# A change to a kernel

A Trainium2 kernel in Tile for eight cores. Each change is traced through the code before it is run; then its result is given, and at the end why.

## The inputs

From the reference program:

~~~python
kernel_name = 'mk_xattn_ffn_d1_seqx_r8_43a415'
~~~

The reference program's inputs, by name, type and shape, before any split over the cores:

~~~text
x: bfloat16 [128, 64, 128]
ctx_1024: bfloat16 [128, 64, 128]
L0_xattn_Wq: bfloat16 [128, 128]
L0_xattn_bq: bfloat16 [128]
L0_xattn_Wk: bfloat16 [128, 128]
L0_xattn_bk: bfloat16 [128]
L0_xattn_Wv: bfloat16 [128, 128]
L0_xattn_bv: bfloat16 [128]
L0_xattn_Wo: bfloat16 [128, 128]
L0_xattn_bo: bfloat16 [128]
L0_ffn_Wr: bfloat16 [8, 128]
L0_ffn_br: bfloat16 [8]
L0_ffn_W1: bfloat16 [8, 512, 128]
L0_ffn_b1: bfloat16 [8, 512]
L0_ffn_W2: bfloat16 [8, 128, 512]
L0_ffn_b2: bfloat16 [8, 128]
~~~

## The kernel

This version passes the check below.

~~~python
from contextlib import ExitStack
from concourse import bass, mybir
from concourse.masks import make_identity
BF = mybir.dt.bfloat16
F16 = mybir.dt.float16
F32 = mybir.dt.float32
I32 = mybir.dt.int32
ALU = mybir.AluOpType
ACTF = mybir.ActivationFunctionType
AX = mybir.AxisListType
R8 = ("core_a", "core_b", "hbm")
SHIFT = 0.0625
SCALE = float(8 ** -0.5)
NORM_LIMIT = 224.0
FORCE_SLOW = False
def input_shard_spec():
    return {
        "x": (R8, None, None),
        "ctx_1024": (R8, None, None),
        "L0_ffn_W1": (R8, None, None),
        "L0_ffn_b1": (R8, None),
        "L0_ffn_W2": (R8, None, None),
    }
def kernel(tc, ins, outs):
    nc = tc.nc
    V, S, G, P = nc.vector, nc.scalar, nc.gpsimd, nc.tensor
    groups = [list(range(8))]
    with ExitStack() as st:
        const = st.enter_context(tc.tile_pool(name="const", bufs=1))
        work = st.enter_context(tc.tile_pool(name="work", bufs=2))
        ps_s = st.enter_context(tc.tile_pool(name="ps_s", bufs=4, space=bass.MemoryType.PSUM))
        ps_a = st.enter_context(tc.tile_pool(name="ps_a", bufs=2, space=bass.MemoryType.PSUM))
        ps_g = st.enter_context(tc.tile_pool(name="ps_g", bufs=2, space=bass.MemoryType.PSUM))
        def pg(dt=F32, n=512):
            return ps_g.tile([128, n], dt, name="pg", tag="pg")
        def ps1():
            return ps_s.tile([128, 512], F32, name="ps", tag="ps")
        def pa(dt=F32, n=512):
            return ps_a.tile([128, n], dt, name="pa", tag="pa")
        def after(*insts):
            hold = ExitStack()
            for i in insts:
                hold.enter_context(tc.issue_after(i.ins))
            return hold
        S.preload_act_table_set("natural_log_exp_and_others")
        X = const.tile([128, 2, 4, 128], BF, name="X")
        C = const.tile([128, 2, 4, 128], BF, name="C")
        xv = ins["x"][:, :, :].rearrange("b s d -> (b s) d").rearrange("(g b p s) d -> g p b (s d)", g=2, b=2, s=2)
        cv = ins["ctx_1024"][:, :, :].rearrange("b s d -> (b s) d").rearrange("(g b p s) d -> g p b (s d)", g=2, b=2, s=2)
        Wn = const.tile([128, 4, 128], BF, name="Wn")
        W1n = const.tile([128, 4, 128], BF, name="W1n")
        W2n = const.tile([128, 512], BF, name="W2n")
        Wrn = const.tile([8, 128], BF, name="Wrn")
        bq_h = const.tile([128, 1], BF, name="bq_h")
        bv_r = const.tile([128, 128], BF, name="bv_r")
        bo_r = const.tile([128, 128], BF, name="bo_r")
        br_r = const.tile([128, 8], BF, name="br_r")
        b1_r = const.tile([128, 512], BF, name="b1_r")
        b2_r = const.tile([128, 1024], BF, name="b2_r")
        def pair(t, g):
            return t[:, g].rearrange("p (b s) d -> p b (s d)", b=2)
        def every_row(ap, n):
            return ap.unsqueeze(0).to_broadcast([128, n])
        nc.sync.dma_start(out=pair(X, 0), in_=xv[0])
        nc.scalar.dma_start(out=Wn[:, 1], in_=ins["L0_xattn_Wk"][:, :])
        nc.sync.dma_start(out=pair(C, 0), in_=cv[0])
        nc.scalar.dma_start(out=Wn[:, 0], in_=ins["L0_xattn_Wq"][:, :])
        nc.sync.dma_start(out=Wn[:, 2], in_=ins["L0_xattn_Wv"][:, :])
        nc.sync.dma_start(out=bq_h[:], in_=ins["L0_xattn_bq"][:].unsqueeze(1))
        nc.sync.dma_start(out=pair(C, 1), in_=cv[1])
        nc.sync.dma_start(out=pair(X, 1), in_=xv[1])
        nc.sync.dma_start(out=bv_r[:], in_=every_row(ins["L0_xattn_bv"][:], 128))
        nc.sync.dma_start(out=W1n[:], in_=ins["L0_ffn_W1"][0].rearrange("(b f) d -> f b d", f=128))
        nc.sync.dma_start(out=b1_r[:], in_=ins["L0_ffn_b1"][0:1, :].to_broadcast([128, 512]))
        nc.sync.dma_start(out=W2n[:], in_=ins["L0_ffn_W2"][0])
        nc.sync.dma_start(out=Wn[:, 3], in_=ins["L0_xattn_Wo"][:, :])
        nc.sync.dma_start(out=bo_r[:], in_=every_row(ins["L0_xattn_bo"][:], 128))
        nc.sync.dma_start(out=Wrn[:], in_=ins["L0_ffn_Wr"][:, :])
        nc.sync.dma_start(out=br_r[:], in_=every_row(ins["L0_ffn_br"][:], 8))
        nc.sync.dma_start(out=b2_r[:], in_=every_row(ins["L0_ffn_b2"][:, :].rearrange("e d -> (e d)"), 1024))
        ident = const.tile([128, 128], BF, name="ident")
        make_identity(nc, ident[:])
        eps = const.tile([128, 1], F32, name="eps")
        G.memset(eps[:], 1e-5)
        m16 = const.tile([128, 16], F32, name="m16")
        G.memset(m16[:], 1.0)
        G.affine_select(out=m16[:], in_=m16[:], pattern=[[-8, 16]], compare_op=ALU.is_ge, fill=0.0, base=0, channel_multiplier=1)
        G.affine_select(out=m16[:], in_=m16[:], pattern=[[8, 16]], compare_op=ALU.is_ge, fill=0.0, base=7, channel_multiplier=-1)
        m8 = const.tile([128, 8], F32, name="m8")
        G.tensor_tensor(out=m8[:], in0=m16[:, 0:8], in1=m16[:, 8:16], op=ALU.add)
        bq_c = const.tile([128, 1], F32, name="bq_c")
        G.tensor_copy(out=bq_c[:], in_=bq_h[:])
        VaM = const.tile([128, 2, 2112], BF, name="VaM")
        G.memset(VaM[:, 0].bitcast(F32), 0.0)
        hm = const.tile([128, 576], BF, name="hm")
        V.memset(hm[:].bitcast(F32), 0.0)
        def diag(t, b, n):
            a = 8 + 16 * b
            return t[64 * b:64 * b + 64, a:a + 32 * n].rearrange("p (h x) -> p h x", x=32)[:, :, 0:8]
        def window(t, h):
            a = 32 * h + 8 - 8 * (h % 2)
            return t[:, a:a + 32]
        for b in range(2):
            V.memset(diag(hm, b, 16), 1.0)
        ones = const.tile([128, 128], BF, name="ones")
        cap = const.tile([128, 128], BF, name="cap")
        tri = const.tile([128, 128], BF, name="tri")
        ident8 = const.tile([128, 128], BF, name="ident8")
        cen = const.tile([128, 128], BF, name="cen")
        WoP = const.tile([128, 4, 128], BF, name="WoP")
        e128 = const.tile([128, 8], F32, name="e128")
        e128h = const.tile([128, 8], BF, name="e128h")
        d8 = const.tile([128, 8], F32, name="d8")
        iota = const.tile([128, 1024], F16, name="iota")
        pcol = const.tile([128, 8], F32, name="pcol")
        idf16 = const.tile([128, 128], F16, name="idf16")
        idf32 = const.tile([128, 128], F32, name="idf32")
        m16b = const.tile([128, 16], BF, name="m16b")
        wst = const.tile([4, 2], F32, name="wst")
        def late_constants():
            G.memset(ones[:], 1.0)
            G.memset(cap[:], NORM_LIMIT / 128.0)
            G.affine_select(out=tri[:], in_=ones[:], pattern=[[1, 128]], compare_op=ALU.is_ge, fill=0.0, base=-1, channel_multiplier=-1)
            G.tensor_scalar(out=ident8[:], in0=ident[:], scalar1=1.0 / (128.0 * SHIFT), scalar2=None, op0=ALU.mult)
            G.tensor_scalar(out=cen[:], in0=ident[:], scalar1=-1.0 / 128.0, scalar2=None, op0=ALU.add)
            G.memset(WoP[:].bitcast(F32), 0.0)
            G.memset(VaM[:, 1].bitcast(F32), 0.0)
            G.iota(e128[:], pattern=[[128, 8]], base=0, channel_multiplier=0, allow_small_or_imprecise_dtypes=True)
            G.tensor_copy(out=e128h[:], in_=e128[:])
            G.iota(d8[:], pattern=[[-1, 8]], base=8, channel_multiplier=0, allow_small_or_imprecise_dtypes=True)
            G.iota(iota[:], pattern=[[1, 1024]], base=0, channel_multiplier=0, allow_small_or_imprecise_dtypes=True)
            G.iota(pcol[:], pattern=[[128, 8]], base=0, channel_multiplier=1, allow_small_or_imprecise_dtypes=True)
            G.tensor_copy(out=idf16[:], in_=ident[:])
            G.tensor_copy(out=idf32[:], in_=ident[:])
            G.tensor_copy(out=m16b[:], in_=m16[:])
            G.memset(wst[:], 1.0)
            G.memset(smax[:], 0.0)
            G.affine_select(out=wst[:, 0:1], in_=wst[:, 0:1], pattern=[[0, 1]], compare_op=ALU.is_ge, fill=0.0, base=1, channel_multiplier=-1)
            G.affine_select(out=wst[:, 1:2], in_=wst[:, 1:2], pattern=[[0, 1]], compare_op=ALU.is_ge, fill=0.0, base=-2, channel_multiplier=1)
        QT = const.tile([128, 2, 512], BF, name="QT")
        QM = const.tile([128, 2, 8, 512], BF, name="QM")
        KT = const.tile([128, 2, 512], BF, name="KT")
        OT = const.tile([128, 2, 2, 256], BF, name="OT")
        WT = const.tile([128, 3, 128], BF, name="WT")
        WoZ = const.tile([128, 4, 128], BF, name="WoZ")
        WrT = const.tile([128, 8], BF, name="WrT")
        Wmine = const.tile([128, 1024], BF, name="Wmine")
        Wall = const.tile([128, 8, 1024], BF, name="Wall")
        smax = const.tile([128, 2, 4], F32, name="smax")
        def rstd_of(mv, name):
            r = work.tile([128, 4], F32, name=name)
            S.activation(out=r[:], in_=mv[:, :, 1], func=ACTF.Ln, bias=eps[:])
            last = S.activation(out=r[:], in_=r[:], func=ACTF.Exp, scale=-0.5)
            return r, last
        def stats_of(src, name):
            st6 = work.tile([128, 4, 6], F32, name=name + "6")
            mv = work.tile([128, 4, 2], F32, name=name)
            for j in range(4):
                V.bn_stats(out=st6[:, j], in_=src(j))
            for j in range(4):
                V.bn_aggr(out=mv[:, j], in_=st6[:, j])
            return mv
        zero = const.tile([128, 512], BF, name="zero")
        def spin(n):
            ps = ps1()
            for _ in range(n):
                P.matmul(out=ps[:], lhsT=zero[:, 0:128], rhs=zero[:], start=True, stop=True)
        V.memset(zero[:].bitcast(F32), 0.0)
        def weights_a():
            pw = pg(BF)
            for i in (1, 0, 2):
                P.transpose(out=pw[:, i * 128:(i + 1) * 128], in_=Wn[:, i], identity=ident[:])
            return pw
        def weights_a2(pw):
            V.tensor_copy(out=WT[:].rearrange("p a b -> p (a b)"), in_=pw[:, 0:384])
        def perm(ap):
            return ap.rearrange("d (x w p) -> d w x p", x=4, w=4)
        def split(ap):
            return ap.rearrange("d (w x p) -> d w x p", x=4, w=4)
        def kproj_a(g):
            pc = pg(BF)
            for j in range(4):
                P.transpose(out=pc[:, j * 128:(j + 1) * 128], in_=C[:, g, j], identity=ident[:])
            return pc
        def kproj_c(g, pc):
            cT = work.tile([128, 512], BF, name="cT")
            (V.tensor_copy if g else S.copy)(out=split(cT[:]), in_=perm(pc[:]))
            return cT
        def kproj_b(g, cT):
            pk = pg()
            P.matmul(out=pk[:], lhsT=WT[:, 1], rhs=cT[:], start=True, stop=True)
            (V.tensor_copy if g else S.copy)(out=KT[:, g], in_=pk[:])
        def vproj(g, cT):
            pv = pg()
            P.matmul(out=pv[:].rearrange("p (a b) -> p a b", a=4), lhsT=ident[:], rhs=bv_r[:].unsqueeze(1).to_broadcast([128, 4, 128]), start=True, stop=False)
            for w in range(4):
                P.matmul(out=pv[:, w * 128:(w + 1) * 128], lhsT=cT[:, w * 128:(w + 1) * 128], rhs=WT[:, 2], start=False, stop=(w == 3))
            for b in range(2):
                (V.tensor_copy if b else S.copy)(out=diag(VaM[:, g], b, 64), in_=pv[64 * b:64 * b + 64].rearrange("p (h d) -> p h d", d=8))
        def qproj_a(g):
            mv = stats_of(lambda j: X[:, g, j], "mv1")
            r, last = rstd_of(mv, "r1")
            return mv, r, last
        def qproj_b(g, mv, r):
            xn = work.tile([128, 4, 128], BF, name="xn")
            for j in range(4):
                V.tensor_scalar(out=xn[:, j], in0=X[:, g, j], scalar1=mv[:, j, 0:1], scalar2=r[:, j:j + 1], op0=ALU.subtract, op1=ALU.mult)
            px = pg(BF)
            for j in range(4):
                P.transpose(out=px[:, j * 128:(j + 1) * 128], in_=xn[:, j], identity=ident[:])
            xT = work.tile([128, 512], BF, name="xT")
            xcopy = V.tensor_copy(out=split(xT[:]), in_=perm(px[:]))
            return xT, xcopy
        def qproj_c(g, xT):
            pq = pg()
            P.matmul(out=pq[:], lhsT=WT[:, 0], rhs=xT[:], start=True, stop=True)
            qcopy = S.activation(out=QT[:, g], in_=pq[:], func=ACTF.Identity, bias=bq_c[:])
            return qcopy
        def qmask(g):
            last = {}
            for s in range(8):
                if s in (2, 6):
                    last["G"] = G.tensor_scalar(out=QM[:, g, s], in0=QT[:, g], scalar1=m8[:, s:s + 1], scalar2=1.0, op0=ALU.mult, op1=ALU.mult)
                elif s == 4:
                    last["S"] = S.mul(out=QM[:, g, s], in_=QT[:, g], mul=m8[:, s:s + 1])
                else:
                    last["V"] = V.tensor_scalar(out=QM[:, g, s], in0=QT[:, g], scalar1=m8[:, s:s + 1], scalar2=None, op0=ALU.mult)
            return list(last.values())
        sqs = {}
        def guard_squares(g):
            sq = work.tile([128, 2, 512], BF, name="sq")
            G.tensor_tensor(out=sq[:, 0], in0=QT[:, g], in1=QT[:, g], op=ALU.mult)
            G.tensor_tensor(out=sq[:, 1], in0=KT[:, g], in1=KT[:, g], op=ALU.mult)
            sqs[g] = sq
        def guard_stats(g):
            sq = sqs[g]
            pn = pg(F32, 128)
            for a in range(2):
                for j in range(4):
                    P.matmul(out=pn[:, (a * 4 + j) * 16:(a * 4 + j + 1) * 16], lhsT=sq[:, a, j * 128:(j + 1) * 128], rhs=m16b[:], start=True, stop=True)
            V.tensor_reduce(out=smax[:, g, 0:2], in_=pn[:].rearrange("p (a b) -> p a b", a=2), axis=AX.X, op=ALU.max)
        def attn(g, slow=False):
            if slow:
                for s in range(8):
                    V.tensor_scalar(out=QM[:, g, s], in0=KT[:, g], scalar1=m8[:, s:s + 1], scalar2=None, op0=ALU.mult)
            kv = KT[:, g].rearrange("d (i k) -> d i k", i=8)
            qn = QT[:, g].rearrange("d (i k) -> d i k", i=8)
            qv = QM[:, g].rearrange("d s (i q) -> d s i q", i=8)
            pav = [pa(), pa()]
            Es = work.tile([128, 4, 16, 64], BF, name="E", bufs=2)
            def scores(w):
                ps = [ps1(), ps1()]
                for b in range(2):
                    for hf in range(2):
                        rs = slice(64 * hf, 64 * hf + 64)
                        P.matmul(out=ps[hf][64 * b:64 * b + 64], lhsT=(qn if slow else kv)[rs, 2 * w + b], rhs=qv[rs, :, 2 * w + b], start=True, stop=True)
                return ps
            def probs(w, ps):
                E = Es[:, w]
                if not slow:
                    for hf in range(2):
                        S.activation(out=E[:, 8 * hf:8 * hf + 8].rearrange("p h q -> p (h q)"), in_=ps[hf][:], func=ACTF.Exp, scale=SCALE)
                    return
                mx = work.tile([128, 16], F32, name="smx")
                D = work.tile([128, 16, 64], F32, name="D", bufs=1)
                for hf in range(2):
                    hs = slice(8 * hf, 8 * hf + 8)
                    ps3 = ps[hf][:].rearrange("p (s k) -> p s k", k=64)
                    V.tensor_reduce(out=mx[:, hs], in_=ps3, axis=AX.X, op=ALU.max)
                    V.tensor_tensor(out=D[:, hs], in0=ps3, in1=mx[:, hs].unsqueeze(2).to_broadcast([128, 8, 64]), op=ALU.subtract)
                En = work.tile([128, 16, 64], BF, name="En", bufs=1)
                S.activation(out=En[:], in_=D[:], func=ACTF.Exp, scale=SCALE)
                for b in range(2):
                    pt = pg(BF, 1024)
                    bs = slice(64 * b, 64 * b + 64)
                    for h in range(16):
                        P.transpose(out=pt[bs, h * 64:(h + 1) * 64], in_=En[bs, h], identity=ident[bs, bs])
                    V.tensor_copy(out=E[bs].rearrange("p h q -> p (h q)"), in_=pt[bs])
            pend = [scores(0), scores(1)]
            yield
            for w in range(4):
                probs(w, pend.pop(0))
                if w < 2:
                    pend.append(scores(w + 2))
                for x in range(2):
                    for h2 in range(2):
                        for c in range(4):
                            h = 8 * x + 2 * c + h2
                            P.matmul(out=pav[x][32 * c:32 * c + 32, w * 64:(w + 1) * 64], lhsT=window(VaM[:, g, w * 512:], h), rhs=Es[:, w, h], start=(w == 0 and h2 == 0), stop=False)
                if w % 2:
                    u = w // 2
                    for x in range(2):
                        for h2 in range(2):
                            for c in range(4):
                                h = 8 * x + 2 * c + h2
                                P.matmul(out=pav[x][32 * c:32 * c + 32, 256 + u * 128:256 + (u + 1) * 128].rearrange("p (r q) -> p r q", r=2), lhsT=window(hm[:], h), rhs=Es[:, 2 * u:2 * u + 2, h], start=False, stop=(u == 1 and h2 == 1))
                yield
            for x in range(2):
                rec = work.tile([128, 256], F32, name="rec")
                S.activation(out=rec[:], in_=pav[x][:, 256:512], func=ACTF.Ln)
                S.activation(out=rec[:], in_=rec[:], func=ACTF.Exp, scale=-1.0)
                V.tensor_tensor(
                    out=OT[:, g, x].rearrange("d (s w p) -> d w s p", s=2, w=4),
                    in0=pav[x][:, 0:256].rearrange("d (w s p) -> d w s p", s=2, w=4),
                    in1=rec[:].rearrange("d (w s p) -> d w s p", s=2, w=4),
                    op=ALU.mult,
                )
        def x1_matmuls(pz, g, tiles, last):
            n = len(tiles)
            a, b = tiles[0], tiles[-1] + 1
            P.matmul(out=pz[:], lhsT=ident[:], rhs=X[:, g, a:b].rearrange("p j d -> p (j d)"), start=True, stop=False)
            P.matmul(out=pz[:].rearrange("p (a b) -> p a b", a=n), lhsT=ident[:], rhs=bo_r[:].unsqueeze(1).to_broadcast([128, n, 128]), start=False, stop=False)
            for x in range(2):
                for j in tiles:
                    P.matmul(out=pz[:, (j - a) * 128:(j - a + 1) * 128], lhsT=OT[:, g, x, (j % 2) * 128:(j % 2 + 1) * 128], rhs=WoZ[:, 2 * x + j // 2], start=False, stop=(last and x == 1 and j == b - 1))
        def x1_halves(g):
            halves = [pa(F32, 256), pa(F32, 256)]
            for c in range(2):
                x1_matmuls(halves[c], g, [2 * c, 2 * c + 1], False)
            return halves
        def route(g):
            pz = pg()
            x1_matmuls(pz, g, [0, 1, 2, 3], True)
            mv = stats_of(lambda j: pz[:, j * 128:(j + 1) * 128], "mv2")
            r, _ = rstd_of(mv, "r2")
            xn = work.tile([128, 4, 128], BF, name="xn2")
            px = pg(BF)
            for j in range(4):
                V.tensor_scalar(out=xn[:, j], in0=pz[:, j * 128:(j + 1) * 128], scalar1=mv[:, j, 0:1], scalar2=r[:, j:j + 1], op0=ALU.subtract, op1=ALU.mult)
            for j in range(4):
                P.transpose(out=px[:, j * 128:(j + 1) * 128], in_=xn[:, j], identity=ident[:])
            xT = work.tile([128, 512], BF, name="xT2")
            V.tensor_copy(out=xT[:], in_=px[:])
            pl = pg(F32, 32)
            pl3 = pl[:].rearrange("p (j e) -> p j e", j=4)
            P.matmul(out=pl3, lhsT=ident[:], rhs=br_r[:].unsqueeze(1).to_broadcast([128, 4, 8]), start=True, stop=False)
            for j in range(4):
                P.matmul(out=pl3[:, j], lhsT=xT[:, j * 128:(j + 1) * 128], rhs=WrT[:], start=False, stop=(j == 3))
            mx = work.tile([128, 4], F32, name="mx")
            V.tensor_reduce(out=mx[:], in_=pl3, axis=AX.X, op=ALU.max)
            w = work.tile([128, 4, 8], F32, name="w")
            V.tensor_tensor(out=w[:], in0=pl3, in1=mx[:].unsqueeze(2).to_broadcast([128, 4, 8]), op=ALU.is_equal)
            V.tensor_tensor(out=w[:], in0=w[:], in1=d8[:].unsqueeze(1).to_broadcast([128, 4, 8]), op=ALU.mult)
            V.tensor_reduce(out=mx[:], in_=w[:], axis=AX.X, op=ALU.max)
            oh = work.tile([128, 4, 8], BF, name="oh")
            V.tensor_tensor(out=oh[:], in0=w[:], in1=mx[:].unsqueeze(2).to_broadcast([128, 4, 8]), op=ALU.is_equal)
            pr = pg(F32, 40)
            pr3 = pr[:, 0:32].rearrange("p (j e) -> p j e", j=4)
            P.matmul(out=pr3, lhsT=ident[:], rhs=e128h[:].unsqueeze(1).to_broadcast([128, 4, 8]), start=True, stop=False)
            P.matmul(out=pr3, lhsT=tri[:], rhs=oh[:], start=False, stop=False)
            for s in range(1, 4):
                P.matmul(out=pr3[:, s:], lhsT=ones[:], rhs=oh[:, 0:4 - s], start=False, stop=False)
            for j in range(4):
                P.matmul(out=pr[:, 32:40], lhsT=cap[:], rhs=oh[:, j], start=False, stop=(j == 3))
            pos = pick(oh, pr3, "pos")
            return xn, oh, pos, pr
        def pick(oh, vals, name):
            t = work.tile([128, 4, 8], F32, name=name + "t")
            V.tensor_tensor(out=t[:], in0=vals, in1=oh[:], op=ALU.mult)
            o = work.tile([128, 4], F32, name=name)
            V.tensor_reduce(out=o[:], in_=t[:], axis=AX.X, op=ALU.add)
            return o
        def matrices(pos, pool_share):
            ph = work.tile([128, 4], F16, name="ph")
            V.tensor_copy(out=ph[:], in_=pos[:])
            Pm = work.tile([128, 4, 1024], BF, name="Pm", bufs=2)
            for j in range(4):
                V.tensor_scalar(out=Pm[:, j], in0=iota[:], scalar1=pos[:, j:j + 1], scalar2=None, op0=ALU.is_equal)
            pp = pg()
            for j in range(4):
                P.matmul(out=pp[:, j * 128:(j + 1) * 128], lhsT=ph[:, j:j + 1].to_broadcast([128, 128]), rhs=idf16[:], start=True, stop=True)
            prow = work.tile([128, 512], F16, name="prow")
            S.copy(out=prow[:], in_=pp[:])
            PT = work.tile([128, 8, 512], BF, name="PT", bufs=2)
            for e in range(8):
                if e in pool_share:
                    G.tensor_scalar(out=PT[:, e], in0=prow[:], scalar1=pcol[:, e:e + 1], scalar2=None, op0=ALU.is_equal)
                else:
                    V.tensor_scalar(out=PT[:, e], in0=prow[:], scalar1=pcol[:, e:e + 1], scalar2=None, op0=ALU.is_equal)
            return Pm, PT
        def weights_o():
            for x in range(2):
                for b in range(2):
                    G.tensor_copy(out=WoP[:, 2 * x + b].rearrange("p (c b r) -> p c b r", c=4, b=2)[:, :, b], in_=Wn[:, 3, x * 64:(x + 1) * 64].rearrange("p (c r) -> p c r", c=4))
            pw = ps_s.tile([128, 1024], BF, name="ps", tag="ps")
            for k in range(4):
                P.transpose(out=pw[:, k * 128:(k + 1) * 128], in_=WoP[:, k], identity=ident[:])
            V.tensor_copy(out=WoZ[:].rearrange("p a b -> p (a b)"), in_=pw[:, 0:512])
            pr_ = ps_s.tile([128, 1024], BF, name="ps", tag="ps")
            P.transpose(out=pr_[:, 0:8], in_=Wrn[:], identity=ident[0:8, 0:8])
            V.tensor_copy(out=WrT[:], in_=pr_[:, 0:8])
        def weights_b():
            pt = ps_s.tile([128, 1024], BF, name="ps", tag="ps")
            for f in range(4):
                P.transpose(out=pt[:, f * 128:(f + 1) * 128], in_=W1n[:, f], identity=ident[:])
            W1T = const.tile([128, 512], BF, name="W1T")
            V.tensor_copy(out=W1T[:], in_=pt[:, 0:512])
            p1 = ps1()
            P.matmul(out=p1[:], lhsT=ident8[:], rhs=b1_r[:], start=True, stop=False)
            P.matmul(out=p1[:], lhsT=cen[:], rhs=W1T[:], start=False, stop=True)
            V.tensor_copy(out=Wmine[:, 0:512], in_=p1[:])
            p2 = ps_s.tile([128, 1024], BF, name="ps", tag="ps")
            for f in range(4):
                P.transpose(out=p2[:, f * 128:(f + 1) * 128], in_=W2n[:, f * 128:(f + 1) * 128], identity=ident[:])
            V.tensor_copy(out=Wmine[:, 512:1024], in_=p2[:, 0:512])
            gather(Wall, Wmine)
        def gather(dst, src):
            with tc.collective(replica_groups=groups, shared_outs=[dst[:]], sems=1) as cc:
                (recv,) = cc.sems
                inc = cc.remote_dma_broadcast_einops(dst[:], src[:], remote_sem=recv, repeat="R p f -> S p R f")
                cc.wait_inc(recv, inc, acquire=[dst[:]])
        ov = outs[0][:, :, :].rearrange("b s d -> (b s d)").rearrange("(r g c p f) -> g c p r f", r=8, g=2, p=128, c=2)
        def experts(xn, Pm, PT, pyu, last):
            xs = work.tile([128, 1024], BF, name="xs")
            for hf in range(2):
                px = ps1()
                for j in range(4):
                    P.matmul(out=px[:], lhsT=xn[:, j], rhs=Pm[:, j, hf * 512:(hf + 1) * 512], start=(j == 0), stop=(j == 3))
                if hf:
                    S.activation(out=xs[:, 512:1024], in_=px[:], func=ACTF.Copy, bias=SHIFT)
                else:
                    V.tensor_scalar(out=xs[:, 0:512], in0=px[:], scalar1=SHIFT, scalar2=None, op0=ALU.add)
            Y = work.tile([128, 8, 128], BF, name="Y")
            Hs = {}
            def up(e):
                ph = ps1()
                H = work.tile([128, 512], BF, name="H", bufs=4)
                for f in range(4):
                    P.matmul(out=ph[:, f * 128:(f + 1) * 128], lhsT=Wall[:, e, f * 128:(f + 1) * 128], rhs=xs[:, e * 128:(e + 1) * 128], start=True, stop=True)
                if e % 2:
                    V.tensor_relu(out=H[:], in_=ph[:])
                else:
                    S.activation(out=H[:], in_=ph[:], func=ACTF.Relu)
                Hs[e] = H
            def down(e2):
                py = ps1()
                P.matmul(out=py[:, 0:256], lhsT=ident[:], rhs=b2_r[:, e2 * 256:(e2 + 1) * 256], start=True, stop=False)
                for k in range(2):
                    e = 2 * e2 + k
                    for f in range(4):
                        P.matmul(out=py[:, k * 128:(k + 1) * 128], lhsT=Hs[e][:, f * 128:(f + 1) * 128], rhs=Wall[:, e, 512 + f * 128:512 + (f + 1) * 128], start=False, stop=(k == 1 and f == 3))
                S.copy(out=Y[:, 2 * e2:2 * e2 + 2].rearrange("p a b -> p (a b)"), in_=py[:, 0:256])
            def back(e2):
                for j in range(4):
                    for e in (2 * e2, 2 * e2 + 1):
                        P.matmul(out=pyu[j // 2][:, (j % 2) * 128:(j % 2 + 1) * 128], lhsT=PT[:, e, j * 128:(j + 1) * 128], rhs=Y[:, e], start=False, stop=(last and e == 7 and j % 2 == 1))
            up(0)
            up(1)
            up(2)
            down(0)
            up(3)
            up(4)
            down(1)
            back(0)
            up(5)
            up(6)
            down(2)
            back(1)
            up(7)
            down(3)
            back(2)
            back(3)
        res = [[const.tile([128, 256], BF, name=f"res{g}{c}") for c in range(2)] for g in range(2)]
        every = [[const.tile([128, 8, 256], BF, name=f"every{g}{c}") for c in range(2)] for g in range(2)]
        def emit(g, c, pyu):
            (V.tensor_copy if c else S.copy)(out=res[g][c][:], in_=pyu[c][:])
            gather(every[g][c], res[g][c])
            nc.sync.dma_start(out=ov[g, c], in_=every[g][c][:])
        def moe(g, xn, Pm, PT):
            pyu = x1_halves(g)
            experts(xn, Pm, PT, pyu, True)
            emit(g, 0, pyu)
            emit(g, 1, pyu)
        def slow_group(g):
            for _ in attn(g, slow=True):
                pass
            xn, oh, rank, _ = route(g)
            esel = pick(oh, e128[:].unsqueeze(1).to_broadcast([128, 4, 8]), "esel")
            pyu = x1_halves(g)
            V.tensor_tensor(out=rank[:], in0=rank[:], in1=esel[:], op=ALU.subtract)
            for p in range(4):
                t = work.tile([128, 4], F32, name="tp")
                a = work.tile([128, 4], F32, name="ap")
                b = work.tile([128, 4], F32, name="bp")
                V.tensor_scalar(out=t[:], in0=rank[:], scalar1=-128.0 * p, scalar2=None, op0=ALU.add)
                V.tensor_scalar(out=a[:], in0=t[:], scalar1=0.0, scalar2=None, op0=ALU.is_ge)
                V.tensor_scalar(out=b[:], in0=t[:], scalar1=128.0, scalar2=None, op0=ALU.is_lt)
                V.tensor_tensor(out=a[:], in0=a[:], in1=b[:], op=ALU.mult)
                V.tensor_tensor(out=t[:], in0=t[:], in1=esel[:], op=ALU.add)
                V.tensor_scalar(out=t[:], in0=t[:], scalar1=1.0, scalar2=None, op0=ALU.add)
                V.tensor_tensor(out=t[:], in0=t[:], in1=a[:], op=ALU.mult)
                V.tensor_scalar(out=t[:], in0=t[:], scalar1=-1.0, scalar2=None, op0=ALU.add)
                Pm, PT = matrices(t, ())
                experts(xn, Pm, PT, pyu, p == 3)
            emit(g, 0, pyu)
            emit(g, 1, pyu)
        allst = const.tile([128, 8, 8], F32, name="allst")
        flag = const.tile([1, 1], I32, name="flag")
        def make_flag():
            gather(allst, smax[:].rearrange("p a b -> p (a b)"))
            m = work.tile([128, 8], F32, name="fm")
            V.tensor_reduce(out=m[:], in_=allst[:].rearrange("p r c -> p c r"), axis=AX.X, op=ALU.max)
            m4 = work.tile([128, 4], F32, name="fm4")
            V.tensor_tensor(out=m4[:], in0=m[:, 0:4], in1=m[:, 4:8], op=ALU.max)
            pf = pg(F32, 130)
            P.transpose(out=pf[0:4, 0:128], in_=m4[:], identity=idf32[:])
            m1 = work.tile([4, 1], F32, name="fm1")
            V.tensor_reduce(out=m1[:], in_=pf[0:4, 0:128], axis=AX.X, op=ALU.max)
            pf2 = pf[:, 128:130]
            P.matmul(out=pf2[0:1, :], lhsT=m1[:], rhs=wst[:], start=True, stop=True)
            m0 = work.tile([1, 1], F32, name="fm0")
            V.tensor_reduce(out=m0[:], in_=pf2[0:1, :], axis=AX.X, op=ALU.max)
            V.tensor_scalar(out=flag[:], in0=m0[:], scalar1=-1.0 if FORCE_SLOW else NORM_LIMIT, scalar2=None, op0=ALU.is_gt)
        def heavy(g):
            rt = route(g)
            V.tensor_reduce(out=smax[:, g, 2:3], in_=rt[3][:, 32:40], axis=AX.X, op=ALU.max)
            return rt[0], matrices(rt[2], (3, 7))
        with tc.block(schedule_with_timeline_sim=True):
            spin(7)
            pw = weights_a()
            mv, r, r0 = qproj_a(0)
            pc = kproj_a(0)
            spin(1)
            weights_a2(pw)
            with after(r0):
                c0 = kproj_c(0, pc)
            xT, xc0 = qproj_b(0, mv, r)
            kproj_b(0, c0)
            spin(1)
            q0 = qproj_c(0, xT)
            done = qmask(0)
            spin(2)
            a0 = attn(0)
            next(a0)
            with after(xc0):
                mv, r, _ = qproj_a(1)
            with after(q0, *done):
                late_constants()
                vproj(0, c0)
                next(a0)
                c1 = kproj_c(1, kproj_a(1))
                xT, _ = qproj_b(1, mv, r)
                qproj_c(1, xT)
                done = qmask(1)
                kproj_b(1, c1)
                next(a0)
                weights_o()
                weights_b()
                vproj(1, c1)
                for _ in a0:
                    pass
            with after(*done):
                guard_squares(0)
                guard_squares(1)
            x0, m0 = heavy(0)
            for _ in attn(1):
                pass
            guard_stats(0)
            guard_stats(1)
            x1, m1 = heavy(1)
            moe(0, x0, *m0)
            make_flag()
            moe(1, x1, *m1)
        fl = nc.values_load(flag[0:1, 0:1], min_val=0, max_val=1)
        with tc.If(fl != 0):
            slow_group(0)
            slow_group(1)
~~~

## The check

Each version is built for the chip and then run in the instruction-level simulator with its race detector on. The run must end, and the outputs must be finite and agree with the reference within bounds. A version can fail by a data race, a semaphore race, a deadlock, NaN or inf, wrong values, a read of memory that it has not written, or a refusal by the build. The simulator fills memory that was never written with NaN and refuses most reads of bytes that still belong to an earlier tile. Tile gives a tile its slot at its first write; tiles of one tag take their slots in the order in which the code first writes them, while other ready work may be reordered; a deadlock over slots is found when the kernel is built. The race detector takes semaphore waits and drains, with what follows from them, as order. Queue order serves between TensorE's matmuls and transposes, except in the row-tile case below; on another engine it does not order a compute instruction's write after an earlier compute instruction's read, whatever the distance. It also counts as data races, when nothing orders them, two engines on one PSUM bank and 32-partition quadrant, reads included; two matmuls from different row tiles of one tiling mode into one bank and quadrant; and two Pool instructions in which different Q7 cores both read or both write the same 16 partitions, the cores being counted from each operand's start partition. A wait on an engine's compute instruction covers its earlier compute instructions. Most reads of SBUF or PSUM bytes last written under another tensor's name are refused, padding included.

## Change 1, to the kernel above

~~~diff
--- before.py
+++ after.py
@@ -123,7 +123,6 @@
             G.affine_select(out=tri[:], in_=ones[:], pattern=[[1, 128]], compare_op=ALU.is_ge, fill=0.0, base=-1, channel_multiplier=-1)
             G.tensor_scalar(out=ident8[:], in0=ident[:], scalar1=1.0 / (128.0 * SHIFT), scalar2=None, op0=ALU.mult)
             G.tensor_scalar(out=cen[:], in0=ident[:], scalar1=-1.0 / 128.0, scalar2=None, op0=ALU.add)
-            G.memset(WoP[:].bitcast(F32), 0.0)
             G.memset(VaM[:, 1].bitcast(F32), 0.0)
             G.iota(e128[:], pattern=[[128, 8]], base=0, channel_multiplier=0, allow_small_or_imprecise_dtypes=True)
             G.tensor_copy(out=e128h[:], in_=e128[:])
@@ -221,8 +220,6 @@
             for s in range(8):
                 if s in (2, 6):
                     last["G"] = G.tensor_scalar(out=QM[:, g, s], in0=QT[:, g], scalar1=m8[:, s:s + 1], scalar2=1.0, op0=ALU.mult, op1=ALU.mult)
-                elif s == 4:
-                    last["S"] = S.mul(out=QM[:, g, s], in_=QT[:, g], mul=m8[:, s:s + 1])
                 else:
                     last["V"] = V.tensor_scalar(out=QM[:, g, s], in0=QT[:, g], scalar1=m8[:, s:s + 1], scalar2=None, op0=ALU.mult)
             return list(last.values())
@@ -313,12 +310,12 @@
             for x in range(2):
                 for j in tiles:
                     P.matmul(out=pz[:, (j - a) * 128:(j - a + 1) * 128], lhsT=OT[:, g, x, (j % 2) * 128:(j % 2 + 1) * 128], rhs=WoZ[:, 2 * x + j // 2], start=False, stop=(last and x == 1 and j == b - 1))
-        def x1_halves(g):
+        def x1_halves(g, pa=pa):
             halves = [pa(F32, 256), pa(F32, 256)]
             for c in range(2):
                 x1_matmuls(halves[c], g, [2 * c, 2 * c + 1], False)
             return halves
-        def route(g):
+        def route(g, pg=pg):
             pz = pg()
             x1_matmuls(pz, g, [0, 1, 2, 3], True)
             mv = stats_of(lambda j: pz[:, j * 128:(j + 1) * 128], "mv2")
@@ -360,7 +357,7 @@
             o = work.tile([128, 4], F32, name=name)
             V.tensor_reduce(out=o[:], in_=t[:], axis=AX.X, op=ALU.add)
             return o
-        def matrices(pos, pool_share):
+        def matrices(pos, pg=pg):
             ph = work.tile([128, 4], F16, name="ph")
             V.tensor_copy(out=ph[:], in_=pos[:])
             Pm = work.tile([128, 4, 1024], BF, name="Pm", bufs=2)
@@ -371,38 +368,41 @@
                 P.matmul(out=pp[:, j * 128:(j + 1) * 128], lhsT=ph[:, j:j + 1].to_broadcast([128, 128]), rhs=idf16[:], start=True, stop=True)
             prow = work.tile([128, 512], F16, name="prow")
             S.copy(out=prow[:], in_=pp[:])
+            return Pm, prow
+        def masks(prow, pool_share):
             PT = work.tile([128, 8, 512], BF, name="PT", bufs=2)
             for e in range(8):
                 if e in pool_share:
                     G.tensor_scalar(out=PT[:, e], in0=prow[:], scalar1=pcol[:, e:e + 1], scalar2=None, op0=ALU.is_equal)
                 else:
                     V.tensor_scalar(out=PT[:, e], in0=prow[:], scalar1=pcol[:, e:e + 1], scalar2=None, op0=ALU.is_equal)
-            return Pm, PT
-        def weights_o():
+            return PT
+        def weights_o_pool():
+            G.memset(WoP[:].bitcast(F32), 0.0)
             for x in range(2):
                 for b in range(2):
                     G.tensor_copy(out=WoP[:, 2 * x + b].rearrange("p (c b r) -> p c b r", c=4, b=2)[:, :, b], in_=Wn[:, 3, x * 64:(x + 1) * 64].rearrange("p (c r) -> p c r", c=4))
-            pw = ps_s.tile([128, 1024], BF, name="ps", tag="ps")
+        def weights_o():
+            pw = pg(BF, 1024)
             for k in range(4):
                 P.transpose(out=pw[:, k * 128:(k + 1) * 128], in_=WoP[:, k], identity=ident[:])
             V.tensor_copy(out=WoZ[:].rearrange("p a b -> p (a b)"), in_=pw[:, 0:512])
-            pr_ = ps_s.tile([128, 1024], BF, name="ps", tag="ps")
-            P.transpose(out=pr_[:, 0:8], in_=Wrn[:], identity=ident[0:8, 0:8])
-            V.tensor_copy(out=WrT[:], in_=pr_[:, 0:8])
+            P.transpose(out=pw[:, 512:520], in_=Wrn[:], identity=ident[0:8, 0:8])
+            V.tensor_copy(out=WrT[:], in_=pw[:, 512:520])
         def weights_b():
-            pt = ps_s.tile([128, 1024], BF, name="ps", tag="ps")
+            pt = pg(BF, 1024)
             for f in range(4):
                 P.transpose(out=pt[:, f * 128:(f + 1) * 128], in_=W1n[:, f], identity=ident[:])
             W1T = const.tile([128, 512], BF, name="W1T")
-            V.tensor_copy(out=W1T[:], in_=pt[:, 0:512])
-            p1 = ps1()
+            S.copy(out=W1T[:], in_=pt[:, 0:512])
+            p1 = pg()
             P.matmul(out=p1[:], lhsT=ident8[:], rhs=b1_r[:], start=True, stop=False)
             P.matmul(out=p1[:], lhsT=cen[:], rhs=W1T[:], start=False, stop=True)
-            V.tensor_copy(out=Wmine[:, 0:512], in_=p1[:])
-            p2 = ps_s.tile([128, 1024], BF, name="ps", tag="ps")
+            S.copy(out=Wmine[:, 0:512], in_=p1[:])
+            p2 = pg(BF, 1024)
             for f in range(4):
                 P.transpose(out=p2[:, f * 128:(f + 1) * 128], in_=W2n[:, f * 128:(f + 1) * 128], identity=ident[:])
-            V.tensor_copy(out=Wmine[:, 512:1024], in_=p2[:, 0:512])
+            S.copy(out=Wmine[:, 512:1024], in_=p2[:, 0:512])
             gather(Wall, Wmine)
         def gather(dst, src):
             with tc.collective(replica_groups=groups, shared_outs=[dst[:]], sems=1) as cc:
@@ -410,7 +410,7 @@
                 inc = cc.remote_dma_broadcast_einops(dst[:], src[:], remote_sem=recv, repeat="R p f -> S p R f")
                 cc.wait_inc(recv, inc, acquire=[dst[:]])
         ov = outs[0][:, :, :].rearrange("b s d -> (b s d)").rearrange("(r g c p f) -> g c p r f", r=8, g=2, p=128, c=2)
-        def experts(xn, Pm, PT, pyu, last):
+        def experts(xn, Pm, prow, pool_share, pyu, last):
             xs = work.tile([128, 1024], BF, name="xs")
             for hf in range(2):
                 px = ps1()
@@ -420,6 +420,7 @@
                     S.activation(out=xs[:, 512:1024], in_=px[:], func=ACTF.Copy, bias=SHIFT)
                 else:
                     V.tensor_scalar(out=xs[:, 0:512], in0=px[:], scalar1=SHIFT, scalar2=None, op0=ALU.add)
+            PT = masks(prow, pool_share)
             Y = work.tile([128, 8, 128], BF, name="Y")
             Hs = {}
             def up(e):
@@ -466,9 +467,10 @@
             (V.tensor_copy if c else S.copy)(out=res[g][c][:], in_=pyu[c][:])
             gather(every[g][c], res[g][c])
             nc.sync.dma_start(out=ov[g, c], in_=every[g][c][:])
-        def moe(g, xn, Pm, PT):
-            pyu = x1_halves(g)
-            experts(xn, Pm, PT, pyu, True)
+        def moe(g, xn, Pm, prow, pyu=None):
+            if pyu is None:
+                pyu = x1_halves(g)
+            experts(xn, Pm, prow, (3, 7), pyu, True)
             emit(g, 0, pyu)
             emit(g, 1, pyu)
         def slow_group(g):
@@ -490,8 +492,8 @@
                 V.tensor_scalar(out=t[:], in0=t[:], scalar1=1.0, scalar2=None, op0=ALU.add)
                 V.tensor_tensor(out=t[:], in0=t[:], in1=a[:], op=ALU.mult)
                 V.tensor_scalar(out=t[:], in0=t[:], scalar1=-1.0, scalar2=None, op0=ALU.add)
-                Pm, PT = matrices(t, ())
-                experts(xn, Pm, PT, pyu, p == 3)
+                Pm, prow = matrices(t)
+                experts(xn, Pm, prow, (), pyu, p == 3)
             emit(g, 0, pyu)
             emit(g, 1, pyu)
         allst = const.tile([128, 8, 8], F32, name="allst")
@@ -502,7 +504,7 @@
             V.tensor_reduce(out=m[:], in_=allst[:].rearrange("p r c -> p c r"), axis=AX.X, op=ALU.max)
             m4 = work.tile([128, 4], F32, name="fm4")
             V.tensor_tensor(out=m4[:], in0=m[:, 0:4], in1=m[:, 4:8], op=ALU.max)
-            pf = pg(F32, 130)
+            pf = pa(F32, 130)
             P.transpose(out=pf[0:4, 0:128], in_=m4[:], identity=idf32[:])
             m1 = work.tile([4, 1], F32, name="fm1")
             V.tensor_reduce(out=m1[:], in_=pf[0:4, 0:128], axis=AX.X, op=ALU.max)
@@ -511,10 +513,10 @@
             m0 = work.tile([1, 1], F32, name="fm0")
             V.tensor_reduce(out=m0[:], in_=pf2[0:1, :], axis=AX.X, op=ALU.max)
             V.tensor_scalar(out=flag[:], in0=m0[:], scalar1=-1.0 if FORCE_SLOW else NORM_LIMIT, scalar2=None, op0=ALU.is_gt)
-        def heavy(g):
-            rt = route(g)
+        def heavy(g, pool):
+            rt = route(g, pool)
             V.tensor_reduce(out=smax[:, g, 2:3], in_=rt[3][:, 32:40], axis=AX.X, op=ALU.max)
-            return rt[0], matrices(rt[2], (3, 7))
+            return rt[0], matrices(rt[2], pool)
         with tc.block(schedule_with_timeline_sim=True):
             spin(7)
             pw = weights_a()
@@ -534,33 +536,36 @@
             next(a0)
             with after(xc0):
                 mv, r, _ = qproj_a(1)
+            with after(q0):
+                weights_b()
             with after(q0, *done):
-                late_constants()
+                xT, _ = qproj_b(1, mv, r)
+                weights_o_pool()
                 vproj(0, c0)
                 next(a0)
                 c1 = kproj_c(1, kproj_a(1))
-                xT, _ = qproj_b(1, mv, r)
                 qproj_c(1, xT)
                 done = qmask(1)
                 kproj_b(1, c1)
+                late_constants()
                 next(a0)
+                next(a0)
+                vproj(1, c1)
                 weights_o()
-                weights_b()
-                vproj(1, c1)
                 for _ in a0:
                     pass
             with after(*done):
                 guard_squares(0)
                 guard_squares(1)
-            x0, m0 = heavy(0)
+            x0, m0 = heavy(0, pg)
             for _ in attn(1):
                 pass
+            x1, m1 = heavy(1, pa)
+            moe(0, x0, *m0)
             guard_stats(0)
             guard_stats(1)
-            x1, m1 = heavy(1)
-            moe(0, x0, *m0)
             make_flag()
-            moe(1, x1, *m1)
+            moe(1, x1, *m1, pyu=x1_halves(1, pg))
         fl = nc.values_load(flag[0:1, 0:1], min_val=0, max_val=1)
         with tc.If(fl != 0):
             slow_group(0)
~~~

### Trace

1. The hunks in order.
- `late_constants` loses `G.memset(WoP...)`.
- `qmask` loses its ScalarE branch, so slot s=4 goes to VectorE.
- `x1_halves`, `route` and `matrices` take a pool function as a parameter (tags pa and pg, two banks each).
- `matrices` is split: it returns `Pm, prow`, and `masks` builds PT.
- `weights_o` is split into `weights_o_pool` (memset and four copies into WoP) and a PE part on one pg bank of 1024 bf16.
- `weights_b` moves from ps to pg and from V to S copies.
- `experts` takes `prow, pool_share` and calls `masks` after xs.
- `moe` takes an optional `pyu`. `slow_group` follows the new signatures.
- `make_flag` takes pf from pa. `heavy` takes a pool.
- The main block reorders calls: `weights_b()` goes up under `after(q0)`, `late_constants()` goes down behind `kproj_b(1, c1)`, guard_stats moves behind `moe(0)`, and a `next(a0)` is added.

2. WoP memset. Who zeroes WoP before the copies and transposes? `weights_o_pool` begins with `G.memset(WoP[:].bitcast(F32), 0.0)`. The four `G.tensor_copy` follow in the same function, and `weights_o()` comes later in the code. Each copy fills half of the columns of `WoP[:, 2 * x + b]`, and the memset fills the rest. The Pool copies stay on each core's own partitions, all operands starting at partition 0. The transposes on PE read tracked data. Closed by that first memset line.

3. qmask. For s=4 the `else` now writes `QM[:, g, 4]` on V, with `scalar1=m8[:, 4:5]` in fp32. The `last` dict holds G and V; `done` is two instructions, and `after(q0, *done)` accepts any number. Every s in 0..7 is still written once. Nothing is missing.

4. `weights_b` in its new place. Issue order in the main block is now: `next(a0)`, `qproj_a(1)`, `with after(q0): weights_b()`, then `with after(q0, *done):` with `qproj_b`, `weights_o_pool`, `vproj(0)`, `next(a0)`, kproj, `qproj_c`, `qmask(1)`, `kproj_b`, and only then `late_constants()`. What does `weights_b` read?
- `P.transpose(out=pt..., in_=W1n[:, f], identity=ident[:])`: W1n comes from a DMA traced at the top, ident from `make_identity`. Written.
- `S.copy(out=W1T[:], in_=pt[:, 0:512])`: f=0..3 cover columns 0..511. Written.
- `P.matmul(out=p1[:], lhsT=ident8[:], rhs=b1_r[:], start=True, stop=False)`: b1_r is from a DMA. Who writes ident8? The only writer is `G.tensor_scalar(out=ident8[:], in0=ident[:], ...)` inside `late_constants`.
- `P.matmul(out=p1[:], lhsT=cen[:], rhs=W1T[:], ...)`: the only writer of cen is also in `late_constants`, `G.tensor_scalar(out=cen[:], ...)`.

5. Does any earlier call of `late_constants` exist? Before, it ran first under `after(q0, *done)`, ahead of `weights_b()`. After the change the name appears once as a call, several statements behind `weights_b()`. The definitions `ident8 = const.tile(...)` and `cen = const.tile(...)` only create the tiles. Tile derives dependencies from the order of tracing: a read traced ahead of the write cannot become a read-after-write. The later `G.tensor_scalar` becomes a write after the read instead, so even a delayed matmul sees no data. With the slot given at first write, ident8 and cen have no bytes of their own when the matmul is traced. So both matmuls read memory never written under those names, whatever the schedule. If that were let through, the simulator's NaN fill would go through p1 into Wmine[:, 0:512] and by gather into every core's Wall; the unwritten read is met before that.

6. Do other readers of late constants stand ahead of the new call? `vproj(0, c0)` reads `VaM[:, 0]`, memset early, with ident and bv_r. `attn(0)` for w=0 uses `window(hm...)` only from w=1, and hm is memset early. `VaM[:, 1]` is zeroed in `late_constants` and filled by `vproj(1, c1)` afterwards. m16b, tri, ones, cap, d8, e128h, iota, pcol, idf16, idf32, wst and smax are read in `heavy`, `guard_stats` and `make_flag`, all later. So only ident8 and cen are hit.

7. The pg ring. In `weights_b` pt, p1 and p2 take pg slots in turn with two banks; pt is released by the S copy into W1T, on which p1's second matmul depends, and each predecessor has readers already traced. In `weights_o`, pw is 1024 bf16 = 2048 bytes, one bank; the transpose into 512:520 stays inside. Its 8-row input shares the bank with 128-row transposes, but the V copy of 0:512 is traced between them, and same-bank accesses of two engines are serialized. No cycle shows there.

8. Pools late in the block. `route(0, pg)` holds pz, px, pl, pr from pg in turn, as in the old code. `attn(1)` takes two pa banks, read by its final V multiply; `route(1, pa)` then takes pa for pz, px, pl and pr, `matrices` takes pp. `moe(0)` takes two pa for `x1_halves`, freed by emit; pf in `make_flag` then takes one. `x1_halves(1, pg)` is evaluated after `make_flag`, behind the two pn of guard_stats. Order of first writes agrees with releases, so no slot deadlock appears.

9. Attention generator. attn yields once after the first scores and once per w, five in all. The code calls `next` four times on a0 and the `for` finishes it; the extra call at the fourth does not exhaust it. `vproj(1)` then precedes `attn(1)`.

10. Masks. `masks` is called in `experts` after xs; prow is a work tile with two buffers. Groups 0 and 1 hold one each; `moe(0)` reads its own before `moe(1)`. In `slow_group` each pass reads prow before the next write. m0 unpacks to `(Pm, prow)`, matching `moe(g, xn, Pm, prow, pyu)`. Nothing breaks.

11. Weighing. The pool moves and the split of `matrices` hold up. The read of ident8 by the first matmul into p1, followed by cen, precedes any writer in program order on every schedule, so it is certain and comes early. The forecast is a failure by a read of memory that was never written; NaN or a refusal at build are lesser variants of the same fault.

Verdict before the run: it reads memory that it has not written, or goes out of bounds (chance of passing: 3 in 100).

### Result

The version read memory that it had not written, or went out of bounds.

~~~text
concourse.bass_interp.WorkerFailure: Worker process crashed during simulation: 1 (exit code 1), 2 (exit code 1), 3 (exit code 1), 4 (exit code 1), 5 (exit code 1), 6 (exit code 1), 7 (exit code 1), 8 (exit code 1)
Worker 1 raised RuntimeError: Attempt to read data for sbuf tensor ident8_163 (id: 28) accessed memory that's uninitialized
(The other workers' errors are in this exception's `raised`, and on stderr.)
~~~

## Trying a fix

Steps 4 and 5 found this fault: the message's `ident8_163` is the tile `ident8` that the first matmul into `p1` reads. `cen` has the same slip. A repair must trace both writers ahead of those matmuls; the head of `weights_b` does so and keeps `late_constants` late.

~~~diff
--- before.py
+++ after.py
@@ -122,6 +122,4 @@
             G.memset(cap[:], NORM_LIMIT / 128.0)
             G.affine_select(out=tri[:], in_=ones[:], pattern=[[1, 128]], compare_op=ALU.is_ge, fill=0.0, base=-1, channel_multiplier=-1)
-            G.tensor_scalar(out=ident8[:], in0=ident[:], scalar1=1.0 / (128.0 * SHIFT), scalar2=None, op0=ALU.mult)
-            G.tensor_scalar(out=cen[:], in0=ident[:], scalar1=-1.0 / 128.0, scalar2=None, op0=ALU.add)
             G.memset(VaM[:, 1].bitcast(F32), 0.0)
             G.iota(e128[:], pattern=[[128, 8]], base=0, channel_multiplier=0, allow_small_or_imprecise_dtypes=True)
@@ -391,4 +389,6 @@
             V.tensor_copy(out=WrT[:], in_=pw[:, 512:520])
         def weights_b():
+            G.tensor_scalar(out=ident8[:], in0=ident[:], scalar1=1.0 / (128.0 * SHIFT), scalar2=None, op0=ALU.mult)
+            G.tensor_scalar(out=cen[:], in0=ident[:], scalar1=-1.0 / 128.0, scalar2=None, op0=ALU.add)
             pt = pg(BF, 1024)
             for f in range(4):
~~~

Both tiles are now written from `ident` before the matmuls into `p1` are traced, so Tile makes those reads wait. No tile is added and each constant keeps one writer. The other late constants are still written before their readers. The remaining risk is a fault hidden so far in the moved pools, such as the order of slots in pa and pg, or in the early gather of `Wall`; the printed code shows no cycle there. Chance of passing: 87 in 100.

The patched version passed the check.

The run confirms the cure: the pool and slot moves passed along with the two relocated writers, though none was tested alone, and the patched version was not run on a chip. The order added is only what the two reads need. The change keeps its early `weights_b()` and late `late_constants()`; just the two Pool lines leave the late group. The main block, ahead of `with after(q0):`, would also serve.

## Why change 1 failed

The deciding rule is that a read waits only for writes traced before it, since Tile takes its dependencies from the accesses to a tile already on record. Before the change, `late_constants()` stood first in its `with after(q0, *done)` block and `weights_b()` came later; change 1 turned that order round.

A chip would be harmed too: the matmuls would take stale bytes as operands, and the product goes through `Wmine` and `gather` to every core's `Wall`.

The trace in hindsight. Steps 4 and 5 decided it.

False: step 6 says that `vproj(0, c0)` reads `VaM[:, 0]`; it writes it, through `out=diag(VaM[:, g], b, 64)`, and the reader is `attn(0)`. Step 6 also counts `pcol` among the tiles read in `heavy`, `guard_stats` and `make_flag`; its reader is `masks`, called by `experts` from `moe`, which is later too. Its conclusion that only `ident8` and `cen` are hit stands.

The first result settles the choice between an unwritten read and NaN or a build refusal left open in step 11. The patched version differs from the failing one only in where those two lines stand, so the pool and slot moves of steps 7 to 10 also passed the check.

To carry over. When a call is moved ahead of a helper that builds constants, list every operand the moved call reads and find the traced write of each one before the new place; here two of them, `ident8` and `cen`, were written only in the helper left behind.
